# A change to a kernel

A Trainium2 kernel in Tile for eight cores. Each change is traced through the code before it is run; then its result is given, and at the end why.

## The inputs

From the reference program:

~~~python
kernel_name = 'mk_adj_preln_d1_adj_r2_b7f4cd'
_drawn_inputs = setup_float32
def setup_float32(seed: int=0):
    np.random.seed(seed)
    _w = jnp.asarray
    def _rec_inputs():
        import jax
        import jax.numpy as jnp
        _gk = jax.random.key(0)
        x = -0.0005207 + 1.001 * jax.random.normal(jax.random.fold_in(_gk, 1), (4096, 128), jnp.float32)
        _a = jax.random.bernoulli(jax.random.fold_in(_gk, 2), 0.00195312, (4096, 4096))
        _a = jnp.logical_or(_a, jnp.swapaxes(_a, -1, -2))
        _a = jnp.logical_or(_a, jnp.eye(4096, dtype=bool))
        _af = _a.astype(jnp.float32)
        adj = _af
        return (x, adj)
    x, adj = _rec_inputs()
    def _L0_gnn_setup():
        import jax, jax.numpy as jnp
        import numpy as np
        N = 4096
        EMB = 128
        EDGE_P = 0.004
        LN_EPS = 1e-05
        def _layernorm(h, g, b):
            mu = jnp.mean(h, axis=-1, keepdims=True)
            var = jnp.mean(jnp.square(h - mu), axis=-1, keepdims=True)
            return (h - mu) * jax.lax.rsqrt(var + LN_EPS) * g + b
        key = jax.random.key(0)
        ks = jax.random.split(key, 10)
        x = jax.random.normal(ks[0], (N, EMB), dtype=jnp.float32)
        adj = (jax.random.uniform(ks[1], (N, N)) < EDGE_P).astype(jnp.float32)
        adj = jnp.fill_diagonal(adj, 1.0, inplace=False)
        s = 1.0 / np.sqrt(EMB)
        W1 = jax.random.normal(ks[2], (EMB, EMB), dtype=jnp.float32) * s
        b1 = jax.random.normal(ks[3], (EMB,), dtype=jnp.float32) * s
        W2 = jax.random.normal(ks[4], (EMB, EMB), dtype=jnp.float32) * s
        b2 = jax.random.normal(ks[5], (EMB,), dtype=jnp.float32) * s
        W3 = jax.random.normal(ks[6], (EMB, EMB), dtype=jnp.float32) * s
        b3 = jax.random.normal(ks[7], (EMB,), dtype=jnp.float32) * s
        ones = jnp.ones((EMB,), jnp.float32)
        zeros = jnp.zeros((EMB,), jnp.float32)
        return {'x': x, 'adj': adj, 'W1': W1, 'b1': b1, 'W2': W2, 'b2': b2, 'W3': W3, 'b3': b3, 'g1': ones, 'be1': zeros, 'g2': ones, 'be2': zeros, 'g3': ones, 'be3': zeros}
    _L0_gnn_all = _L0_gnn_setup()
    _L0_gnn_in = {k: v for k, v in _L0_gnn_all.items() if k in ('W1', 'b1', 'W2', 'b2', 'W3', 'b3', 'g1', 'be1', 'g2', 'be2', 'g3', 'be3')}
    del _L0_gnn_all
    return {'x': x, 'adj': adj, 'L0_gnn_W1': _L0_gnn_in['W1'], 'L0_gnn_b1': _L0_gnn_in['b1'], 'L0_gnn_W2': _L0_gnn_in['W2'], 'L0_gnn_b2': _L0_gnn_in['b2'], 'L0_gnn_W3': _L0_gnn_in['W3'], 'L0_gnn_b3': _L0_gnn_in['b3'], 'L0_gnn_g1': _L0_gnn_in['g1'], 'L0_gnn_be1': _L0_gnn_in['be1'], 'L0_gnn_g2': _L0_gnn_in['g2'], 'L0_gnn_be2': _L0_gnn_in['be2'], 'L0_gnn_g3': _L0_gnn_in['g3'], 'L0_gnn_be3': _L0_gnn_in['be3']}
def setup_float32(seed=0):
    import zlib
    import numpy as np
    out = dict(_drawn_inputs(seed))
    spreads = {'L0_gnn_g1': (1.0, 0.2),
     'L0_gnn_be1': (0.0, 0.1),
     'L0_gnn_g2': (1.0, 0.2),
     'L0_gnn_be2': (0.0, 0.1),
     'L0_gnn_g3': (1.0, 0.2),
     'L0_gnn_be3': (0.0, 0.1)}
    factors = {}
    for name, (base, spread) in spreads.items():
        noise = np.random.default_rng([zlib.crc32(name.encode()), seed]).standard_normal(out[name].shape)
        drawn = base * np.exp(spread * noise) if base else spread * noise
        out[name] = jnp.asarray(drawn.astype(out[name].dtype))
    for name, factor in factors.items():
        out[name] = (out[name] * factor).astype(out[name].dtype)
    return out
def setup_inputs():
    return {k: jnp.asarray(v).astype(jnp.bfloat16) for k, v in setup_float32(0).items()}
~~~

## The kernel

This version passes the check below.

~~~python
import concourse.bass as bass
import concourse.tile as tile
from concourse import mybir
F32 = mybir.dt.float32
BF16 = mybir.dt.bfloat16
ALU = mybir.AluOpType
ACTF = mybir.ActivationFunctionType
R = 8
NB = 4
E = 128
EPS = 1e-5
GROUPS = [list(range(8))]
CHUNKS = ((1024,) * 4, (2048, 2048), (2048, 2048), (2048, 1024, 1024))
ACT_EVAC = (0, 2, 4, 6, 8, 10, 12, 14)
ENGINES = {mybir.EngineType.PE, mybir.EngineType.DVE, mybir.EngineType.Activation, mybir.EngineType.Pool}
CORES = ("core_a", "core_b", "hbm")
def input_shard_spec():
    return {"x": (CORES, None), "adj": (CORES, None)}
def kernel(tc, ins, outs):
    nc = tc.nc
    P = "L0_gnn_"
    ins = {k: (v[:] if len(v.shape) == 1 else v[:, :]) for k, v in ins.items()}
    out = outs[0][:, :]
    adj_v = ins["adj"].rearrange("(b p) c -> b p c", b=NB)
    x_v = ins["x"].rearrange("(b p) e -> p b e", b=NB)
    with tc.sbuf_pool(name="sb", bufs=1) as sb, \
         tc.psum_pool(name="pst", bufs=3) as pst, \
         tc.psum_pool(name="psa", bufs=1) as psa, \
         tc.psum_pool(name="psm", bufs=1) as psm:
        def S(shape, dt, name):
            return sb.tile(shape, dt, name=name)
        adj_sb = [[S([128, w], BF16, f"adj{b}_{c}") for c, w in enumerate(CHUNKS[b])] for b in range(NB)]
        x_sb = S([128, NB, E], BF16, "x_sb")
        W = [S([128, E], BF16, f"w{l}") for l in range(3)]
        bb = [S([128, E], BF16, f"bb{l}") for l in range(3)]
        gcol = [S([128, 1], BF16, f"gc{l}") for l in range(2)]
        bcol = [S([128, 1], BF16, f"bc{l}") for l in range(2)]
        grow = [S([128, E], BF16, f"gr{l}") for l in range(3)]
        brow = [S([128, E], BF16, f"br{l}") for l in range(3)]
        def row(name):
            return ins[P + name].unsqueeze(0).to_broadcast([128, E])
        def col(name):
            return ins[P + name].unsqueeze(1)
        recv = [[S([128, R, E], BF16, f"rv{l}_{b}") for b in range(NB)] for l in range(3)]
        fin = [S([64, R, 2, E], BF16, f"fin{b}") for b in range(NB)]
        shared = [t[:] for r_ in recv for t in r_] + [t[:] for t in fin]
        ov = out.rearrange("(r b p q) e -> b p r q e", r=R, b=NB, q=2)
        adjT = [S([128, R * NB, 128], BF16, f"adjT{b}") for b in range(NB)]
        deg4, sqd4, dinv4, epsd4, epsdd4 = [S([128, NB], F32, n) for n in ("deg", "sqd", "dinv", "epsd", "epsdd")]
        deg, sqd, dinv, epsd, epsd2 = [[t[:, b:b + 1] for b in range(NB)] for t in (deg4, sqd4, dinv4, epsd4, epsdd4)]
        h1a = S([128, NB, E], F32, "h1")
        h1 = [h1a[:, b, :] for b in range(NB)]
        res = [None] * NB
        bd = [[None] * NB, [None] * NB]
        bed = [[None] * NB, [None] * NB]
        xo = [None] * NB
        Wf, bf = [None, None], [None, None]
        def lhs(a, r, b):
            return adjT[a][:, NB * r + b, :]
        with tc.collective(replica_groups=GROUPS, shared_outs=shared, sems=16) as cc, \
             tc.manual_schedule(engines=ENGINES):
            def exchange(dst, src, k):
                inc = cc.remote_dma_broadcast_einops(
                    dst, src, remote_sem=cc.sems[k], repeat="R p f -> S p R f")
                cc.wait_inc(cc.sems[k], inc, acquire=[dst])
            wz = S([128, 512], BF16, "wz")
            nc.vector.memset(wz[:], 0.0)
            wp = psa.tile([128, 512], F32, name="wp", tag="acc3")
            def warm_pe(n):
                for _ in range(n):
                    nc.tensor.matmul(wp[:], lhsT=wz[:, :128], rhs=wz[:], start=True, stop=True)
            idb = S([128, 128], BF16, "idb")
            nc.gpsimd.memset(idb[:], 0.0)
            nc.gpsimd.affine_select(out=idb[:], in_=idb[:], compare_op=ALU.not_equal, fill=1.0,
                                    base=0, pattern=[[-1, 128]], channel_multiplier=1)
            ones = S([128, 1], BF16, "ones")
            nc.vector.memset(ones[:], 1.0)
            epsc = S([128, 1], F32, "epsc")
            nc.vector.memset(epsc[:], EPS)
            nc.scalar.dma_start(out=x_sb[:], in_=x_v)
            nc.scalar.dma_start(out=W[0][:], in_=ins[P + "W1"])
            nc.scalar.dma_start(out=bb[0][:], in_=row("b1"))
            for b in range(NB):
                off = 0
                for t, w in zip(adj_sb[b], CHUNKS[b]):
                    nc.sync.dma_start(out=t[:], in_=adj_v[b, :, off:off + w])
                    off += w
            for l in range(2):
                nc.sync.dma_start(out=W[l + 1][:], in_=ins[P + f"W{l+2}"])
                nc.sync.dma_start(out=gcol[l][:], in_=col(f"g{l+1}"))
                nc.sync.dma_start(out=bcol[l][:], in_=col(f"be{l+1}"))
                nc.sync.dma_start(out=bb[l + 1][:], in_=row(f"b{l+2}"))
            for l in range(3):
                nc.sync.dma_start(out=grow[l][:], in_=row(f"g{l+1}"))
                nc.sync.dma_start(out=brow[l][:], in_=row(f"be{l+1}"))
            warm = S([128, 1], F32, "warm")
            nc.scalar.activation(warm[:], epsc[:], ACTF.Sqrt)
            h0 = S([128, NB, E], BF16, "h0")
            h0t = S([128, NB, 128], BF16, "h0t")
            st0 = S([128, NB, 6], F32, "st0")
            mv0 = S([128, NB, 2], F32, "mv0")
            rs0 = S([128, NB], F32, "rs0")
            def l0_stats():
                for b in range(NB):
                    nc.vector.bn_stats(st0[:, b, :], x_sb[:, b, :])
                for b in range(NB):
                    nc.vector.bn_aggr(mv0[:, b, :], st0[:, b, :])
            def l0_sqrt():
                nc.scalar.activation(rs0[:], mv0[:, :, 1], ACTF.Sqrt, bias=epsc[:])
            def l0_norm():
                nc.vector.reciprocal(rs0[:], rs0[:])
                for b in range(NB):
                    nc.vector.tensor_scalar(h0[:, b, :], x_sb[:, b, :], mv0[:, b, 0:1], rs0[:, b:b + 1],
                                            op0=ALU.subtract, op1=ALU.mult)
            def l0_t():
                pt = psa.tile([128, NB, 128], BF16, name="l0t", tag="acc0")
                for b in range(NB):
                    nc.tensor.transpose(pt[:, b, :], h0[:, b, :], idb[:])
                nc.scalar.activation(h0t[:], pt[:], ACTF.Relu)
            def l0_mm():
                pm = psa.tile([128, NB, E], F32, name="l0m", tag="acc1")
                for b in range(NB):
                    nc.tensor.matmul(pm[:, b, :], lhsT=h0t[:, b, :], rhs=W[0][:], start=True, stop=True)
                nc.vector.tensor_tensor(h1a[:], pm[:], bb[0][:].unsqueeze(1).to_broadcast([128, NB, E]), op=ALU.add)
            cen = S([128, 128], BF16, "cen")
            G, bcb = [None, None], [None, None]
            def fold_prep(l):
                gcf = S([128, 1], F32, f"gcf{l}")
                nc.vector.tensor_copy(gcf[:], gcol[l][:])
                bcb[l] = S([128, 128], BF16, f"bcb{l}")
                nc.vector.tensor_copy(bcb[l][:], bcol[l][:].to_broadcast([128, 128]))
                G[l] = S([128, E], BF16, f"G{l}")
                nc.vector.tensor_scalar(G[l][:], W[l + 1][:], gcf[:], None, op0=ALU.mult)
            def fold(l):
                pm = pst.tile([128, 2, E], F32, name="pmf", tag="u")
                nc.tensor.matmul(pm[:, 0, :], lhsT=cen[:], rhs=G[l][:], start=True, stop=True)
                nc.tensor.matmul(pm[:, 1, :], lhsT=bcb[l][:], rhs=W[l + 1][:], start=True, stop=True)
                Wf[l] = S([128, E], BF16, f"wf{l}")
                nc.vector.tensor_copy(Wf[l][:], pm[:, 0, :])
                bf[l] = S([128, E], F32, f"bf{l}")
                nc.vector.tensor_tensor(bf[l][:], pm[:, 1, :], bb[l + 1][:], op=ALU.add)
            def mk_bd(l, b):
                bd[l][b] = S([128, E], F32, f"bd{l}_{b}")
                nc.gpsimd.tensor_scalar(bd[l][b][:], bf[l][:], dinv[b], None, op0=ALU.mult)
            def mk_bed(l, b):
                bed[l][b] = S([128, E], F32, f"bed{l}_{b}")
                nc.gpsimd.tensor_scalar(bed[l][b][:], brow[l][:], sqd[b], None, op0=ALU.mult)
            def mk_xo(b):
                xo[b] = S([128, E], F32, f"xo{b}")
                nc.gpsimd.tensor_tensor(xo[b][:], x_sb[:, b, :], brow[2][:], op=ALU.add)
            def trans(k):
                b, c = divmod(k, 4)
                pt = pst.tile([128, 8, 128], BF16, name="ptr", tag="u")
                j, off = 0, 1024 * c
                while off >= CHUNKS[b][j]:
                    off -= CHUNKS[b][j]
                    j += 1
                for g in range(8):
                    nc.tensor.transpose(pt[:, g, :], adj_sb[b][j][:, off + 128 * g:off + 128 * g + 128], idb[:])
                dst = adjT[b][:, 8 * c:8 * c + 8, :]
                if k in ACT_EVAC:
                    nc.scalar.copy(dst, pt[:])
                else:
                    nc.vector.tensor_copy(dst, pt[:])
            pr = psm.tile([128, NB], F32, name="pr")
            def rows(k):
                b, c = divmod(k, 4)
                for g in range(8 * c, 8 * c + 8):
                    nc.tensor.matmul(pr[:, b:b + 1], lhsT=adjT[b][:, g, :], rhs=ones[:], start=(g == 0), stop=(g == 31))
                if c == 3:
                    nc.scalar.activation(sqd[b], pr[:, b:b + 1], ACTF.Sqrt)
                    nc.vector.reciprocal(dinv[b], sqd[b])
                    hs = S([128, E], BF16, f"hs0_{b}")
                    nc.vector.tensor_scalar(hs[:], h1[b], dinv[b], None, op0=ALU.mult)
                    exchange(recv[0][b][:], hs[:], b)
            warm_pe(6)
            l0_stats()
            for k in range(16):
                trans(k)
                if k >= 2:
                    rows(k - 2)
                if k == 0:
                    l0_sqrt()
                elif k == 1:
                    l0_norm()
                elif k == 3:
                    l0_t()
                elif k == 4:
                    l0_mm()
            def make_layer(l):
                acc = [psa.tile([128, E], F32, name=f"acc{a}", tag=f"acc{a}") for a in range(NB)]
                def agg(a, b):
                    for r in range(R):
                        nc.tensor.matmul(acc[a][:], lhsT=lhs(a, r, b), rhs=recv[l][b][:, r, :],
                                         start=(b == 0 and r == 0), stop=(b == NB - 1 and r == R - 1))
                return acc, agg
            acc, agg = make_layer(0)
            agg(0, 0)
            rows(14)
            rows(15)
            for b in range(NB):
                res[b] = S([128, E], F32, f"res0_{b}")
                nc.scalar.mul(res[b][:], h1[b], sqd[b])
            nc.vector.tensor_copy(deg4[:], pr[:])
            nc.vector.tensor_scalar(epsd4[:], deg4[:], EPS, None, op0=ALU.mult)
            nc.vector.tensor_tensor(epsdd4[:], deg4[:], epsd4[:], op=ALU.mult)
            nc.vector.tensor_scalar(cen[:], idb[:], 1.0 / E, None, op0=ALU.subtract)
            fold_prep(0)
            fold_prep(1)
            def epi_y(l, a, acc):
                y[a] = S([128, E], F32 if l == 2 else BF16, f"y{l}_{a}")
                nc.vector.scalar_tensor_tensor(y[a][:], acc[a][:], 0.0, res[a][:], op0=ALU.max, op1=ALU.add)
            def epi_stats(l, a):
                st = S([128, 6], F32, f"st{l+1}_{a}")
                mv[a] = S([128, 2], F32, f"mv{l+1}_{a}")
                rp[a] = S([128, 1], F32, f"rp{l}_{a}")
                nc.vector.bn_stats(st[:], y[a][:])
                return lambda: nc.vector.bn_aggr(mv[a][:], st[:])
            def epi_t(l, a):
                yt[a] = S([128, 128], BF16, f"yt{l}_{a}")
                pt = pst.tile([128, 128], BF16, name="pt", tag="u")
                nc.tensor.transpose(pt[:], y[a][:], idb[:])
                nc.scalar.copy(yt[a][:], pt[:])
                nc.scalar.activation(rp[a][:], mv[a][:, 1:2], ACTF.Sqrt, bias=epsd2[a], scale=deg[a])
            def epi_rcp(a):
                nc.vector.reciprocal(rp[a][:], rp[a][:])
            def epi_mm(l, a):
                pm = pst.tile([128, E], F32, name="pm", tag="u")
                nc.tensor.matmul(pm[:], lhsT=yt[a][:], rhs=Wf[l][:], start=True, stop=True)
                hs = S([128, E], BF16, f"hs{l+1}_{a}")
                nc.vector.scalar_tensor_tensor(hs[:], pm[:], rp[a][:], bd[l][a][:], op0=ALU.mult, op1=ALU.add)
                exchange(recv[l + 1][a][:], hs[:], (l + 1) * NB + a)
            def epi_res(l, a):
                ds = S([128, 1], F32, f"ds{l}_{a}")
                nc.vector.tensor_scalar(ds[:], deg[a], rp[a][:], None, op0=ALU.mult)
                nm = S([128, 1], F32, f"nm{l}_{a}")
                nc.vector.tensor_scalar(nm[:], mv[a][:, 0:1], ds[:], -1.0, op0=ALU.mult, op1=ALU.mult)
                u = S([128, E], F32, f"u{l}_{a}")
                nc.scalar.activation(u[:], y[a][:], ACTF.Identity, bias=nm[:], scale=ds[:])
                t = S([128, E], F32, f"t{l}_{a}")
                nc.gpsimd.tensor_tensor(t[:], u[:], grow[l][:], op=ALU.mult)
                res[a] = S([128, E], F32, f"res{l+1}_{a}")
                nc.gpsimd.tensor_tensor(res[a][:], t[:], bed[l][a][:], op=ALU.add)
            def out_sqrt(a):
                nc.scalar.activation(rp[a][:], mv[a][:, 1:2], ACTF.Sqrt, bias=epsd[a])
            t2 = [S([128, E], F32, f"t2_{a}") for a in range(NB)]
            def out_t(a):
                nc.vector.scalar_tensor_tensor(t2[a][:], y[a][:], mv[a][:, 0:1], grow[2][:],
                                               op0=ALU.subtract, op1=ALU.mult)
            def out_o(a):
                o = S([128, E], BF16, f"o_{a}")
                nc.vector.scalar_tensor_tensor(o[:], t2[a][:], rp[a][:], xo[a][:], op0=ALU.mult, op1=ALU.add)
                k = 3 * NB + a
                inc = 0
                for q in range(2):
                    inc += cc.remote_dma_broadcast_einops(
                        fin[a][:, :, q, :], o[q:128:2, :], remote_sem=cc.sems[k], repeat="R p f -> S p R f")
                cc.wait_inc(cc.sems[k], inc, acquire=[fin[a][:]])
                nc.sync.dma_start(out=ov[a], in_=fin[a][:])
            y, mv, rp, yt = [None] * NB, [None] * NB, [None] * NB, [None] * NB
            for l in range(2):
                if l > 0:
                    acc, agg = make_layer(l)
                for b in (0, 1):
                    for a in range(NB):
                        if l or a or b:
                            agg(a, b)
                        if l > 0 and b == 0:
                            if a == 0:
                                epi_t(l - 1, NB - 1)
                            elif a == 1:
                                epi_rcp(NB - 1)
                                epi_mm(l - 1, NB - 1)
                        if l > 0 and b == 1:
                            epi_res(l - 1, a)
                        if l == 0 and b == 1 and a in (1, 2):
                            fold(a - 1)
                if l == 0:
                    for b in range(NB):
                        mk_bd(0, b)
                for b in range(NB):
                    mk_bed(l, b)
                for a in range(NB):
                    agg(a, 2)
                    if a:
                        epi_t(l, a - 1)
                    agg(a, 3)
                    epi_y(l, a, acc)
                    if a:
                        epi_rcp(a - 1)
                    aggr = epi_stats(l, a)
                    if a:
                        epi_mm(l, a - 1)
                    aggr()
                for b in range(NB):
                    if l == 0:
                        mk_bd(1, b)
                    else:
                        mk_xo(b)
            acc, agg = make_layer(2)
            agg(0, 0)
            epi_t(1, NB - 1)
            agg(1, 0)
            epi_rcp(NB - 1)
            epi_mm(1, NB - 1)
            for a in range(NB):
                epi_res(1, a)
            agg(0, 1)
            agg(1, 1)
            agg(0, 2)
            agg(1, 2)
            agg(0, 3)
            epi_y(2, 0, acc)
            g0 = epi_stats(2, 0)
            agg(1, 3)
            g0()
            out_sqrt(0)
            epi_y(2, 1, acc)
            out_t(0)
            g1 = epi_stats(2, 1)
            epi_rcp(0)
            g1()
            out_sqrt(1)
            out_o(0)
            out_t(1)
            epi_rcp(1)
            out_o(1)
            for a in (2, 3):
                for b in range(NB):
                    agg(a, b)
                epi_y(2, a, acc)
                epi_stats(2, a)()
                out_sqrt(a)
                out_t(a)
                epi_rcp(a)
                out_o(a)
~~~

## The check

Each version is built for the chip and then run in the instruction-level simulator with its race detector on. The run must end, and the outputs must be finite and agree with the reference within bounds. A version can fail by a data race, a semaphore race, a deadlock, NaN or inf, wrong values, a read of memory that it has not written, or a refusal by the build. The simulator fills memory that was never written with NaN and refuses most reads of bytes that still belong to an earlier tile. Tile gives a tile its slot at its first write; tiles of one tag take their slots in the order in which the code first writes them, while other ready work may be reordered; a deadlock over slots is found when the kernel is built.

## Change 1, to the kernel above

~~~diff
--- before.py
+++ after.py
@@ -10,7 +10,7 @@
 E = 128
 EPS = 1e-5
 GROUPS = [list(range(8))]
-CHUNKS = ((1024,) * 4, (2048, 2048), (2048, 2048), (2048, 1024, 1024))
+CHUNKS = ((1024,) * 4,) * 4
 ACT_EVAC = (0, 2, 4, 6, 8, 10, 12, 14)
 ENGINES = {mybir.EngineType.PE, mybir.EngineType.DVE, mybir.EngineType.Activation, mybir.EngineType.Pool}
 CORES = ("core_a", "core_b", "hbm")
@@ -57,7 +57,7 @@
         Wf, bf = [None, None], [None, None]
         def lhs(a, r, b):
             return adjT[a][:, NB * r + b, :]
-        with tc.collective(replica_groups=GROUPS, shared_outs=shared, sems=16) as cc, \
+        with tc.collective(replica_groups=GROUPS, shared_outs=shared, sems=17) as cc, \
              tc.manual_schedule(engines=ENGINES):
             def exchange(dst, src, k):
                 inc = cc.remote_dma_broadcast_einops(
@@ -110,8 +110,9 @@
             def l0_norm():
                 nc.vector.reciprocal(rs0[:], rs0[:])
                 for b in range(NB):
-                    nc.vector.tensor_scalar(h0[:, b, :], x_sb[:, b, :], mv0[:, b, 0:1], rs0[:, b:b + 1],
-                                            op0=ALU.subtract, op1=ALU.mult)
+                    eng = nc.vector if b < 2 else nc.gpsimd
+                    eng.tensor_scalar(h0[:, b, :], x_sb[:, b, :], mv0[:, b, 0:1], rs0[:, b:b + 1],
+                                      op0=ALU.subtract, op1=ALU.mult)
             def l0_t():
                 pt = psa.tile([128, NB, 128], BF16, name="l0t", tag="acc0")
                 for b in range(NB):
@@ -177,16 +178,15 @@
             l0_stats()
             for k in range(16):
                 trans(k)
+                if k == 0:
+                    l0_sqrt()
+                    l0_norm()
+                elif k == 4:
+                    l0_t()
+                elif k == 5:
+                    l0_mm()
                 if k >= 2:
                     rows(k - 2)
-                if k == 0:
-                    l0_sqrt()
-                elif k == 1:
-                    l0_norm()
-                elif k == 3:
-                    l0_t()
-                elif k == 4:
-                    l0_mm()
             def make_layer(l):
                 acc = [psa.tile([128, E], F32, name=f"acc{a}", tag=f"acc{a}") for a in range(NB)]
                 def agg(a, b):
@@ -250,13 +250,18 @@
             def out_o(a):
                 o = S([128, E], BF16, f"o_{a}")
                 nc.vector.scalar_tensor_tensor(o[:], t2[a][:], rp[a][:], xo[a][:], op0=ALU.mult, op1=ALU.add)
-                k = 3 * NB + a
-                inc = 0
-                for q in range(2):
-                    inc += cc.remote_dma_broadcast_einops(
-                        fin[a][:, :, q, :], o[q:128:2, :], remote_sem=cc.sems[k], repeat="R p f -> S p R f")
-                cc.wait_inc(cc.sems[k], inc, acquire=[fin[a][:]])
-                nc.sync.dma_start(out=ov[a], in_=fin[a][:])
+                n = 2 if a == NB - 1 else 1
+                w = 64 // n
+                for h in range(n):
+                    k = 3 * NB + a + h
+                    dst = fin[a][w * h:w * h + w, :, :, :]
+                    inc = 0
+                    for q in range(2):
+                        inc += cc.remote_dma_broadcast_einops(
+                            dst[:, :, q, :], o[2 * w * h + q:2 * w * (h + 1):2, :],
+                            remote_sem=cc.sems[k], repeat="R p f -> S p R f")
+                    cc.wait_inc(cc.sems[k], inc, acquire=[dst])
+                    nc.sync.dma_start(out=ov[a, w * h:w * h + w], in_=dst)
             y, mv, rp, yt = [None] * NB, [None] * NB, [None] * NB, [None] * NB
             for l in range(2):
                 if l > 0:
~~~

### Trace

1. The diff, in order.
 - `CHUNKS` becomes four 1024-wide tiles for every `b`. It touches `adj_sb`, the load loop and `trans`.
 - `sems=16` becomes `sems=17`.
 - `l0_norm` sends b=2,3 to `nc.gpsimd`. It touches `x_sb`, `mv0`, `rs0` and `h0`.
 - The main loop calls `l0_sqrt` and `l0_norm` at k=0, `l0_t` at k=4 and `l0_mm` at k=5, now ahead of `rows(k - 2)`. It touches tags acc0 and acc1, `h0t` and `h1a`.
 - `out_o` splits the last block's exchange into two partition halves, with k = 15 and 16. It touches `fin[3]`, `o` and `ov`.

2. `CHUNKS`. The load loop runs `off` through 0, 1024, 2048, 3072 and fills each `[128, 1024]` tile from `adj_v[b, :, off:off + w]`. `zip` pairs four tiles with four widths, so all 4096 columns arrive. In `trans(0)`, b=0, c=0, so j=0 and off=0. In `trans(6)`, b=1, c=2, off=2048: two subtractions give j=2, off=0. In `trans(15)`, b=3, c=3, off=3072: three subtractions give j=3, off=0, and the loop stops because 0 >= 1024 is false. The slice end is at most 0+128·7+128=1024, inside the tile. Names `adj{b}_{c}` stay distinct, and bytes per partition remain 4·4096·2=32768, so space does not move. There are five more SP loads, each into its own tile, so no load shares a buffer with another.

3. `sems=17`. The indices used are 0–3 for layer 0, `(l + 1) * NB + a` giving 4–11, then 12, 13, 14 for a=0..2. For a=3, `k = 3 * NB + a + h` is 15 and 16. The highest is 16, so 17 semaphores suffice. Does any index serve two exchanges? For a=2, n=1 gives h=0 only and k=14; none repeats. The Trainium skill gives 256 hardware semaphores per NeuronCore, of which some are reserved, so one more is a small draw.

4. `l0_norm` on the Pool engine. Operands: `x_sb[:, b, :]` bf16 in SBUF, two fp32 `[128,1]` pointers in SBUF, output `h0` bf16 in SBUF. None is PSUM, so the Pool's missing PSUM access does not arise. Both pointers share a dtype. `mk_bd` shows the same builder on that engine with one pointer; here the second op is `mult` with another pointer, an ordinary two-op form.
 Who writes the inputs? `x_sb` comes from the scalar-queue load, `mv0` from `bn_aggr` on DVE, `rs0` from ACT `Sqrt` and then the DVE `reciprocal` in place. The reciprocal is written before the loop, so the Pool's read of `rs0` is a tracked dependency across engines. The two Pool instructions write disjoint `h0[:, 2]` and `h0[:, 3]`, and each core reads only its own 16 partitions, so the skill's warning about stale partitions between Pool cores has nothing to act on. The Pool's earlier `memset` and `affine_select` touch only `idb`. All four `h0` blocks are written at k=0, ahead of `l0_t` at k=4.

5. Loop order and values. Does `rows(3)` still read a finished `h1`? `rows(3)` has c=3 and reads `h1[0]` in the `hs` multiply; it runs at k=5. The new body at k=5 is `trans(5)`, `l0_mm()`, `rows(3)`, so `h1a` is written in code order before the read. Left after `rows`, the k=5 call would have come too late; the hunk moves the block above `rows`, which closes it. `l0_t` at k=4 writes `h0t` before `l0_mm` reads it, and `W[0]` and `bb[0]` are loaded.

6. Could the moved code block? Engines listed in `ENGINES` follow code order.
 - ACT: copy for `trans(0)`, then `l0_sqrt`, copy for `trans(2)`, copy for `trans(4)`, then the Relu.
 - DVE: stats, reciprocal, two norms, copy for `trans(1)`, and so on.
 - PE: `trans(0)`, `trans(1)`, `trans(2)`, `rows(0)`, `trans(3)`, …

 `pst` has three slots. `trans(3)` needs slot 0, freed by ACT's first copy. `trans(4)` needs a free slot; that of `trans(1)` is freed by a DVE copy that follows the norms, which follow `l0_sqrt`, which follows the copy of `trans(0)` and the stats. None waits on `trans(4)`. `l0_t` waits for DVE and Pool norms that need nothing later from PE. `l0_mm` waits for the Relu, which is behind the copy of `trans(4)`, already issued by PE. The DVE add comes after the copy of `trans(5)`, whose transposes precede `l0_mm` on PE. No cycle appears.

7. PSUM tags. First writes remain `wp` in acc3, `l0t` in acc0, `l0m` in acc1; the `acc` tiles of layer 0 come afterwards, `agg(0, 0)` after k=15. `l0t` is read by the Relu, `l0m` by the add, both before those slots change hands. The four `l0m` matmuls each start and stop on disjoint columns. `pr` is alone in its bank: its four column groups run one after another, rows(3) ending b=0 before rows(4) starts b=1. A bank-wide clear of bits hits only finished columns, and data stays.

8. `out_o`, a=0: n=1, w=64, h=0, `dst = fin[0][0:64]`, source `o[0 + q:128:2]`, 64 rows; `ov[0, 0:64]` has shape [64, 8, 2, 128], equal to `dst`. The old transfer is reproduced.
 a=3: n=2, w=32. h=0: `dst = fin[3][0:32]`, source rows q, q+2, …, 62+q, 32 rows. h=1: `fin[3][32:64]`, source `o[64 + q:128:2]`, 32 rows. Row 2p+q goes to partition p, slot q, matching `(r b p q)`, and `ov[3, 32:64]` stores the same p range. Each `dst[:, :, q, :]` is [32, 8, 128] against 32 source rows.

9. Do the halves interfere? Each half sums `inc` over its two broadcasts and waits on its own semaphore, so an early arrival of h=1 cannot satisfy the wait for h=0. The acquire `[dst]` names exactly the region that the following store reads. A peer's h=1 write may land while the store of h=0 reads; the partitions are 0–31 and 32–63, disjoint. If tracking were coarser and held h=1's send behind the h=0 store, that store needs only h=0 arrivals, which every core sends unconditionally, so that cannot lock. `fin` stays listed whole in `shared_outs`.

10. Weighing. No certain fault was met. The riskiest new access is the store of a `fin[3]` half while the other half is arriving; `k = 3 * NB + a + h` with `acquire=[dst]` gives it separate semaphores and disjoint partitions. Next is `h1` in `rows(3)`, closed by placing `l0_mm()` above `rows(k - 2)`. A small residue lies in how the builder takes a partial acquire. The forecast is a pass.

Verdict before the run: it passes the check (chance of passing: 88 in 100).

### Result

The version passed the check.

## Why change 1 passed

A near version read memory that it had not written, or went out of bounds:

~~~text
concourse.bass_interp.WorkerFailure: Worker process crashed during simulation: 1 (exit code 1), 2 (exit code 1), 3 (exit code 1), 4 (exit code 1), 5 (exit code 1), 6 (exit code 1), 7 (exit code 1), 8 (exit code 1)
Worker 1 raised RuntimeError: Attempt to read data for sbuf tensor h1_164 (id: 64) accessed memory that's uninitialized
(The other workers' errors are in this exception's `raised`, and on stderr.)
~~~

From that version to this one:

~~~diff
--- before.py
+++ after.py
@@ -179,6 +179,4 @@
             for k in range(16):
                 trans(k)
-                if k >= 2:
-                    rows(k - 2)
                 if k == 0:
                     l0_sqrt()
@@ -188,4 +186,6 @@
                 elif k == 5:
                     l0_mm()
+                if k >= 2:
+                    rows(k - 2)
             def make_layer(l):
                 acc = [psa.tile([128, E], F32, name=f"acc{a}", tag=f"acc{a}") for a in range(NB)]
~~~

The place most easily broken is the read of `h1[0]` in `rows(3)`, where `nc.vector.tensor_scalar(hs[:], h1[b], dinv[b], ...)` runs because c == 3. The change delays `l0_mm()`, the only writer of `h1a`, from k == 4 to k == 5. At k == 5 the loop also calls `rows(k - 2)`, which is `rows(3)`.

Tile takes dependencies in the order in which the code states the accesses. The read has a producer only if `l0_mm()` is called first. The moved lines `if k >= 2:` / `rows(k - 2)`, now after the `elif k == 5:` arm, give that order.

The near version differs only there. With `rows(k - 2)` ahead of the chain, `rows(3)` reads `h1` before anything has written it. Its message says so: "Attempt to read data for sbuf tensor h1_164 ... accessed memory that's uninitialized". In the kernel before the change, `l0_mm` at k == 4 came after `rows(2)`, which does not read `h1`, so `rows` could stand first.

The other new risk, the split of the last output exchange, is kept right by `k = 3 * NB + a + h`, giving 15 and 16 within `sems=17`, and by `acquire=[dst]`. The later store reads exactly `dst`, so it waits for that half's count.

On a chip. No chip run of this version is shown, and a pass in the simulator leaves that open.

The trace in hindsight. The forecast was right, and step 5 decided it: it named the fault that the near version shows and the moved lines that close it. Step 6 says the copy for `trans(4)` was "already issued by PE"; a copy runs on ACT, and only its transposes are PE's, which leaves the no-cycle argument standing. Step 9's "each half sums `inc`" holds: two pushes per half on a semaphore of its own. The result settles, for build and simulator, the one doubt that step 10 left open, the acquire of part of `fin[3]`; it also bears out step 4's reading that the Pool takes `tensor_scalar` with two pointers. Step 10 ranked the `fin[3]` store above the `h1` read; the near version's failure came from the latter.

To carry over. When a loop's producer call is moved to a later trip, run that trip by hand and check that the producer is called before the consumer in the same trip. Here `l0_mm()` must precede `rows(3)` at k == 5.
